# A change to a kernel

A Trainium2 kernel in raw Bass. Each change is traced through the code before it is run; then its result is given, and at the end why.

## The inputs

From the reference program:

~~~python
kernel_name = 'mk_lm_tower_d1_tok_ids4096_r4_ae824a'
~~~

The reference program's inputs, by name, type and shape:

~~~text
x: int32 [4, 1024]
mask_BS_i1_0: int32 [4, 1024]
mask_BS_i0_1: int32 [4, 1024]
L0_tok_weight: float32 [8000, 1024]
L0_tok_lora_A_cl: float32 [8000, 128]
L0_tok_lora_B_cl: float32 [128, 1024]
L0_tok_lora_A_lm: float32 [8000, 128]
L0_tok_lora_B_lm: float32 [128, 1024]
L0_tok_lora_A_cl_prime: float32 [8000, 128]
L0_tok_lora_B_cl_prime: float32 [128, 1024]
L0_attn_Wq: float32 [1024, 1024]
L0_attn_Wk: float32 [256, 1024]
L0_attn_Wv: float32 [256, 1024]
L0_attn_Wo: float32 [1024, 1024]
L0_ffn_up: float32 [16, 64, 256]
L0_ffn_down: float32 [16, 256, 64]
L0_ffn_perm: int32 [1024]
~~~

## The kernel

This version passes the check below. Parts that the changes do not touch are left out, as marked.

~~~python
import concourse.bass as bass
from concourse import mybir
from contextlib import ExitStack
F32 = mybir.dt.float32
F32R = mybir.dt.float32r
I32 = mybir.dt.int32
ALU = mybir.AluOpType
ACT = mybir.ActivationFunctionType
AX_X = mybir.AxisListType.X
P = 128
B, S, D = 4, 1024, 1024
V, R = 8000, 128
NH, NKV = 32, 8
HD = D // NH
GQ = NH // NKV
T = S // P
KT = D // P
H = S // 2
FH, FD, FM = 16, 64, 256
MT = 2 + NKV
SCALE = float(HD) ** -0.5
EPS = 1e-5
NEG = -3.0e38
C_B, C_V, C_M, C_O, C_U, NCHUNK = 0, 4, 6, 16, 24, 28
# ... lines 25 to 27 left out
PIECES = [(qt, kh, j) for qt in range(T) for kh in range(qt // 4 + 1) for j in range(GQ)]
NPIECE = len(PIECES)
FIRST = 4 * GQ
USES = [("P", k) for k in range(FIRST + 2)] + [("T", 0)] + [("P", k) for k in range(FIRST + 2, NPIECE)] + [("T", 1)]
# ... lines 32 to 37 stand in the diff
    q0 = max(H * qh, P * kt)
    return q0, H * (qh + 1) - q0
def uses_of(n):
    first = sum(SPREAD[:n])
    return list(range(first, first + SPREAD[n]))
def piece_width(k):
    qt, kh, _ = PIECES[k]
# ... lines 45 to 47 left out
def program(nc, ids, mask1, mask0, table_w, table_a1, table_a23, chunks, down, cos, sin, perm_up, perm_down, out):
    with ExitStack() as ctx:
        def sb(name, shape, dt=F32):
            return ctx.enter_context(nc.sbuf_tensor(name, shape, dt))
        def sem(name):
            return ctx.enter_context(nc.semaphore(name))
        qk_dram = nc.dram_tensor("qk_dram", (2, MT * P, S), F32, kind="Internal").ap()
        y_dram = nc.dram_tensor("y_dram", (2 * D, S), F32, kind="Internal").ap()
        z_dram = nc.dram_tensor("z_dram", (D, S), F32, kind="Internal").ap()
        m_dram = nc.dram_tensor("m_dram", (2, 2, 2, FIRST, P), F32, kind="Internal").ap()
        h = sb("h", [P, T, D])
        x_hi = sb("x_hi", [P, KT, S], F32R)
        x_lo = sb("x_lo", [P, KT, S], F32R)
        ring = sb("ring", [P, 8, 1024], F32R)
        kst = sb("kst", [P, 2, S], F32R)
        work = sb("work", [P, 3, GQ, H])
        v_all = sb("v_all", [P, T, NKV * HD])
        vg = sb("vg", [P, 2, T, HD])
# ... lines 66 to 76 stand in the diff
        stats = sb("stats", [P, T, 2, 6])
        mv = sb("mv", [P, T, 2])
        ve = sb("ve", [P, T])
        sd = sb("sd", [P, T])
        rstd = sb("rstd", [P, T])
        nwt = sb("nwt", [P, T])
        mx = sb("mx", [P, 2, GQ, T, 3])
        negm = sb("negm", [P, 2, 2, FIRST])
        m_hi = sb("m_hi", [FIRST, 2, P], F32R)
# ... lines 86 to 118 stand in the diff
        raw_in = [sem(f"raw_in{u}") for u in range(2)]
# ... lines 120 to 126 stand in the diff
        emb_ps = sem("emb_ps")
        h_set = sem("h_set")
        st_set = sem("st_set")
        mv_set = sem("mv_set")
        ln_ve = sem("ln_ve")
        ln_sd = sem("ln_sd")
        ln_nw = sem("ln_nw")
        y_set = sem("y_set")
        y_ps = sem("y_ps")
        y_hi = sem("y_hi")
        y_lo = sem("y_lo")
        v_ps = sem("v_ps")
        v_set = sem("v_set")
# ... lines 140 to 164 left out
        o_lo = sem("o_lo")
        op_ps = sem("op_ps")
# ... lines 167 to 179 stand in the diff
        f_set = sem("f_set")
        stored = sem("stored")
# ... lines 182 to 187 left out
        @block.sync
        def _(sp):
# ... lines 190 to 197 stand in the diff
                sp.dma_start(raw[:, u, :], chunks[bass.ds(c, 1), :, :].rearrange("o p n -> (o p) n")).then_inc(raw_in[u], 16)
            def load_group(b, g, u, x):
                cols = slice(H * x, H * x + H)
                for row, half in ((0, 0), (1, 1), (2, 0)):
                    sp.dma_start(f32(ring[HD * row:HD * row + HD, 4 * u:4 * u + GQ, cols]),
                                 qk_dram[half, bass.ds((2 + g) * P, P), cols].rearrange("(j d) n -> d j n", d=HD)).then_inc(qk_in[u][x], 16)
# ... lines 204 to 206 left out
            def max_rows(gi, u, x):
                gate(mx_rd, gi * NUSE + USES.index(("T", x)) + 3)
                sp.dma_start(m_dram[0, u, x, :, :], f32(m_hi[:, x, :])).then_inc(m_st, 16)
                sp.dma_start(m_dram[1, u, x, :, :], f32(m_lo[:, x, :])).then_inc(m_st, 16)
                gate(m_st, (gi * 2 + x + 1) * 32)
# ... lines 212 to 221 stand in the diff
                        gate(p_lo, (b * MT + m) * 2 + hf + 3)
                        for x, src in ((0, r_hi), (1, r_lo)):
                            sp.dma_start(qk_dram[x, bass.ds(m * P, P), H * hf:H * hf + H], f32(src[:, hf, :])).then_inc(p_out[hf], 16)
# ... lines 225 to 232 left out
                for m in range(6, MT):
# ... lines 234 to 236 left out
                    if m == 8:
                        max_rows(b * NKV, 0, 0)
                for hf in range(2):
                    gate(p_out[hf], (b + 1) * (MT * 32) + 32)
# ... lines 241 to 246 stand in the diff
                    if ahead:
                        gate(st_ps, gi * NSTEP + 8)
                        load_group(b, g + 2, u, 0)
                        gate(st_ps, gi * NSTEP + NSTEP)
                        load_group(b, g + 2, u, 1)
                    max_rows(gi + 1, 1 - u, 1)
                with sp.Fori(0, 3) as gg:
# ... lines 254 to 263 stand in the diff
                with sp.Fori(0, T) as t:
                    gate(y_lo, (b * 2 + 1) * T + t + 3)
# ... lines 266 to 271 stand in the diff
                for x in range(4):
                    cols = slice(2 * P * x, 2 * P * x + 2 * P)
                    sp.dma_start(z_sb[:, :, cols], z_dram[:, cols].rearrange("(k p) n -> p k n", p=P)).then_inc(z_in[x], 16)
                with sp.Fori(0, T) as t:
# ... lines 276 to 282 stand in the diff
            pool.sem_inc(p_lo, 2)
            pool.sem_inc(o_lo, 2)
            pool.memset(ident[:], 0.0).then_inc(consts, 1)
# ... lines 286 to 292 left out
            pool.wait_ge(idx_ok, 1)
            def gate(s, value):
                pool.wait_ge(s, value)
                pool.sem_inc(gate_pool, 1)
# ... lines 297 to 317 stand in the diff
                def rotated_lo(m, hf):
                    gate(p_hi, (b * MT + m) * 2 + hf + 1)
                    pool.tensor_tensor(r_lo[:, hf, :], r_cos[:, hf, :], f32(r_hi[:, hf, :]), ALU.subtract).then_inc(p_lo, 1)
# ... lines 321 to 330 left out
                def group(g, u, first=False, last=False):
                    gi = b * NKV + g
                    for n in range(NSTEP):
                        if n in DIAG:
                            gate(e_set, gi * NSTEP + n + 2)
                            pool.affine_select(out=work[:, n % 3, :, 0:P], in_=work[:, n % 3, :, 0:P], compare_op=ALU.is_ge,
                                               fill=0.0, base=0, pattern=[[0, GQ], [1, P]], channel_multiplier=-1).then_inc(e_mask, 1)
                        if n == 2 and not first:
                            split_attn(g - 1, 1)
                        if n == 3 and not last:
                            if not first:
                                gate(o_ps, gi * 2)
# ... lines 343 to 348 stand in the diff
                    col = x_lo[:, bass.ds(g, 1), H * qh:H * qh + H].rearrange("p o n -> p (o n)")
                    src = x_hi[:, bass.ds(g, 1), H * qh:H * qh + H].rearrange("p o n -> p (o n)")
                    pool.tensor_tensor(col, attn[:, qh, :], f32(src), ALU.subtract).then_inc(o_lo, 1)
                gate(v_set, (b + 1) * T + 4)
                values(0, 0)
                group(0, 0, first=True)
                with pool.Fori(0, 3) as gg:
                    group(gg * 2 + 1, 1)
# ... lines 357 to 384 stand in the diff
            act.sem_inc(e_set, 1)
            act.sem_inc(gel_set, 2)
            def gate(s, value):
                act.wait_ge(s, value)
                act.sem_inc(gate_act, 1)
# ... lines 390 to 418 stand in the diff
                    act.activation(r_hi[:, hf, :], r_cos[:, hf, :], ACT.Copy).then_inc(p_hi, 1)
                with act.Fori(0, MT // 2 - 1) as mm:
                    for u in range(2):
                        rotated_hi(mm * 2 + u, 0)
                        gate(p_ps, (b * MT + mm * 2 + u + 1) * 2)
                        split_hi(b, mm + 4, 2 + u, u)
                        rotated_hi(mm * 2 + u, 1)
# ... lines 426 to 432 stand in the diff
                        act.wait_ge(st_ps, gi * NSTEP + n + 1)
                        act.activation(work[:, n % 3, :, 0:w], ps[:, 0:GQ, 0:w], ACT.Exp, scale=SCALE).then_inc(e_set, 1)
                        if n == 1 and not first:
# ... lines 436 to 441 stand in the diff
                                   attn[:, qh, :], ACT.Copy).then_inc(o_hi, 1)
                group(0, first=True)
# ... lines 444 to 465 stand in the diff
            dve.sem_inc(h_set, 2)
            dve.sem_inc(y_lo, 2)
            dve.sem_inc(p_out[0], 32)
            dve.sem_inc(p_out[1], 32)
            dve.sem_inc(mx_rd, 2)
# ... lines 471 to 474 left out
            def gate(s, value):
                dve.wait_ge(s, value)
                dve.sem_inc(gate_dve, 1)
            chain = [0]
            def link(ins):
# ... lines 480 to 548 stand in the diff
                    gate(p_ps, r + 1)
                    bank = ps[:, 2 * u + hf, :]
                    v.tensor_tensor(r_sin[:, hf, :], bank, sin_sb[:, H * hf:H * hf + H], ALU.mult).then_inc(p_sin, 1)
                    v.tensor_tensor(r_cos[:, hf, :], bank, cos_sb[:, H * hf:H * hf + H], ALU.mult).then_inc(p_cos, 1)
# ... lines 553 to 602 left out
                def group(g, u, first=False, last=False):
                    for n in range(NSTEP):
                        todo = [] if last else uses_of(n)
                        for k in todo[:2]:
                            maximum(g + 1, 1 - u, k)
                        if n == 1 and not first:
                            normalise_attn(g - 1, 1)
                        if n == 3 + LAG:
                            normalise_attn(g, 0)
                        for k in todo[2:]:
                            maximum(g + 1, 1 - u, k)
                group(0, 0, first=True)
                with dve.Fori(0, 3) as gg:
                    group(gg * 2 + 1, 1)
# ... lines 617 to 634 stand in the diff
                        gate(z_out[u], (b * (FH // 4) + pp // 2) * 16)
                    gate(dn_ps, b * (FH // 2) + pp + 1)
                    v.tensor_copy(d_out[:, u, :], ps[:, 4 + 2 * u:6 + 2 * u, :].rearrange("p a n -> p (a n)")).then_inc(dn_set, 1)
                with dve.Fori(0, T // 2) as tt:
                    for u in range(2):
# ... lines 640 to 646 stand in the diff
            def gate(s, value):
                pe.wait_ge(s, value)
                pe.sem_inc(gate_pe, 1)
# ... lines 650 to 704 stand in the diff
                    terms = [(l, rr) for k in range(KT) for l, rr in halves(
                        hi(2 + u)[:, P * k:P * k + P], lo(2 + u)[:, P * k:P * k + P],
                        x_hi[:, k, H * hf:H * hf + H], x_lo[:, k, H * hf:H * hf + H])]
                    for k, (l, rr) in enumerate(terms):
                        last = mm_(ps[:, 2 * u + hf, :], l, rr, start=k == 0, stop=k == len(terms) - 1)
# ... lines 710 to 775 left out
                def group(g, u, own, half, first=False, last=False):
                    for n in range(NSTEP):
                        todo = shares([] if last else uses_of(n), 4)
                        def maxima(k):
                            for x in todo[k]:
                                maximum(g + 1, 1 - u, x, half)
                        maxima(0)
                        scores(g, u, n, own)
                        before = (g, u, n - LAG) if n >= LAG else (g - 1, 1 - u, NSTEP + n - LAG)
                        maxima(1)
                        if n >= LAG or not first:
                            weighted(*before, False)
                            maxima(2)
                            weighted(*before, True)
                        else:
                            maxima(2)
                        maxima(3)
# ... lines 793 to 796 left out
                group(7, 1, 3, 4, last=True)
                for n in range(NSTEP - LAG, NSTEP):
# ... lines 799 to 832 stand in the diff
                    for hf in range(2):
                        for m in range(2):
                            for e in range(2):
                                w0 = ((2 * pp + e) * 2 + m) * FD
                                last = mm_(ps[FD * e:FD * e + FD, 4 + 2 * (pp % 2) + hf, :], down_sb[:, w0:w0 + FD],
# ... lines 838 to 862 left out
    wv = a["L0_attn_Wv"].T.reshape(2, 4, P, 256).transpose(0, 2, 1, 3).reshape(2, P, 1024)
# ... lines 864 to 870 left out
    inv = (np.float32(1.0) / np.float32(10000.0) ** (np.arange(0, HD, 2, dtype=np.float32) / np.float32(HD))).astype(np.float32)
    ang = np.outer(np.arange(S, dtype=np.float32), inv).astype(np.float32)
    cos = np.tile(np.repeat(np.cos(ang).T, 2, 0), (4, 1)).astype(np.float32)
    sin = (np.tile(np.repeat(np.sin(ang).T, 2, 0), (4, 1)) * np.tile(np.array([[1.0], [-1.0]]), (64, 1))).astype(np.float32)
    perm = a["L0_ffn_perm"].astype(np.int32) if a["L0_ffn_perm"].dtype != np.int32 else a["L0_ffn_perm"]
    perm_up = np.tile(perm.reshape(FH, FD), (1, 2)).T
    perm_down = perm.reshape(FH // 2, P).T
# ... lines 878 to 893 left out
~~~

## The check

Each version is built for the chip and then run in the instruction-level simulator with its race detector on. The run must end, and the outputs must be finite and agree with the reference within bounds. A version can fail by a data race, a semaphore race, a deadlock, NaN or inf, wrong values, a read of memory that it has not written, or a refusal by the build. The simulator fills memory that was never written with NaN and refuses most reads of bytes that still belong to an earlier tile. The race detector takes semaphore waits and drains, with what follows from them, as order. Queue order serves between TensorE's matmuls and transposes, except in the row-tile case below; on another engine it does not order a compute instruction's write after an earlier compute instruction's read, whatever the distance. It also counts as data races, when nothing orders them, two engines on one PSUM bank and 32-partition quadrant, reads included; two matmuls from different row tiles of one tiling mode into one bank and quadrant; and two Pool instructions in which different Q7 cores both read or both write the same 16 partitions, the cores being counted from each operand's start partition. A wait on an engine's compute instruction covers its earlier compute instructions. Most reads of SBUF or PSUM bytes last written under another tensor's name are refused, padding included.

## Change 1, to the kernel above

~~~diff
--- before.py
+++ after.py
@@ -32,6 +32,8 @@
 NUSE = len(USES)
 SPREAD = [6, 4, 3, 2, 5, 5, 5, 5, 5, 4, 3, 3]
 START = [[], []] + [list(range(NUSE * n // 6, NUSE * (n + 1) // 6)) for n in range(6)]
+V_BANKS = [0, 1, 4, 5]
+V_TURNS = {0: T - 2, 3: T - 1}
 LAG = 2
 def step_range(n):
     qh, kt = STEPS[n]
@@ -66,11 +68,11 @@
         raw = sb("raw", [P, 2, 1024])
         cos_sb = sb("cos_sb", [P, S])
         sin_sb = sb("sin_sb", [P, S])
-        a_rows = sb("a_rows", [P, 2, 3 * R])
         attn = sb("attn", [P, 2, H])
+        r_hi = sb("r_hi", [P, 2, H], F32R)
         rden = sb("rden", [P, H // HD, HD])
+        a_own = sb("a_own", [P, 2, 3 * R], F32R)
         rcol = sb("rcol", [P, H // HD, 1])
-        r_hi = sb("r_hi", [P, 2, H], F32R)
         ident = sb("ident", [P, P])
         causal = sb("causal", [P, P])
         ones = sb("ones", [P, HD])
@@ -86,33 +88,43 @@
         m_lo = sb("m_lo", [FIRST, 2, P], F32R)
         idx_raw = sb("idx_raw", [P, 3, B * T], I32)
         idx_neg = sb("idx_neg", [P, 3, B * T], I32)
-        idx_all = sb("idx_all", [P, B * T, 3], I32)
-        idx_now = sb("idx_now", [P, 2, 3], I32)
+        idx_all = sb("idx_all", [P, 3, B * T + T // 2], I32)
+        w_now = sb("w_now", [P, T], I32)
+        a_now = sb("a_now", [P, 2, 2, T // 2], I32)
         pu = sb("pu", [P, FH], I32)
-        pu_now = sb("pu_now", [P, 2, 1], I32)
         pd = sb("pd", [P, FH // 2], I32)
-        pd_now = sb("pd_now", [P, 2, 1], I32)
         ps = ctx.enter_context(nc.psum_tensor("ps", [P, 8, 512], F32))
         r_lo = attn[:].bitcast(F32R)
+        attn_flat = attn[:].rearrange("p u n -> p (u n)")
+        a_rows = [attn_flat[:, 0:3 * R], attn_flat[:, 3 * R:6 * R], rden[:].rearrange("p c i -> p (c i)")[:, 0:3 * R],
+                  vg[:].rearrange("p u t n -> p (u t n)")[:, 0:3 * R]]
+        a_t = [a_own[:], r_hi[:].rearrange("p u n -> p (u n)")[:, 0:6 * R].rearrange("p (x n) -> p x n", x=2)]
         flat = work[:].rearrange("p a j n -> p (a j n)")
-        w_rows = flat[:, 0:2048].rearrange("p (u n) -> p u n", u=2)
         y = flat[:, 2048:4096].rearrange("p (u n) -> p u n", u=2)
         r_cos = flat[:, 0:1024].rearrange("p (u n) -> p u n", u=2)
         r_sin = flat[:, 1024:2048].rearrange("p (u n) -> p u n", u=2)
         r_swap = flat[:, 2048:3072].rearrange("p (u n) -> p u n", u=2)
         gel = flat[:, 0:4096].rearrange("p (a m n) -> p a m n", a=4, m=2)
         d_out = flat[:, 4096:6144].rearrange("p (u n) -> p u n", u=2)
-        kflat = kst[:].rearrange("p u n -> p (u n)")
-        a_t = kflat[:, 0:1536].rearrange("p (u x n) -> p u x n", u=2, x=2)
+        b_w = ring[:, 0:6, :].rearrange("p a n -> p (a n)").rearrange("p (c x n) -> p c x n", c=4, x=2)
         down_sb = v_all[:].rearrange("p t n -> p (t n)")
         z_sb = x_hi[:].bitcast(F32)
         def hi(s):
             return ring[:, 2 * s, :]
         def lo(s):
             return ring[:, 2 * s + 1, :]
+        def slot(c):
+            if c < C_V:
+                return b_w[:, c, 0, :], b_w[:, c, 1, :], 768
+            if c == C_V + 1:
+                return kst[:, 0, :], kst[:, 1, :], 1024
+            s = {C_V: 3, C_M: 2, C_M + 1: 3}[c]
+            return hi(s), lo(s), 1024
         def f32(ap):
             return ap.bitcast(F32)
         loaded = sem("loaded")
+        tables_in = sem("tables_in")
+        pu_set = sem("pu_set")
         consts = sem("consts")
         idx_ok = sem("idx_ok")
         prep = sem("prep")
@@ -120,7 +132,8 @@
         w_hi = sem("w_hi")
         w_lo = sem("w_lo")
         idx_cp = sem("idx_cp")
-        gathered = [sem(f"gathered{u}") for u in range(2)]
+        w_in = [sem(f"w_in{u}") for u in range(4)]
+        a_in = [sem(f"a_in{u}") for u in range(4)]
         at_ps = sem("at_ps")
         at_hi = sem("at_hi")
         at_lo = sem("at_lo")
@@ -167,13 +180,11 @@
         op_set = sem("op_set")
         y_out = sem("y_out")
         down_in = sem("down_in")
-        pu_cp = sem("pu_cp")
-        t_in = [sem(f"t_in{u}") for u in range(2)]
+        t_in = [sem(f"t_in{u}") for u in range(4)]
         up_ps = sem("up_ps")
         gel_set = sem("gel_set")
         dn_ps = sem("dn_ps")
         dn_set = sem("dn_set")
-        pd_cp = sem("pd_cp")
         z_out = [sem(f"z_out{u}") for u in range(2)]
         z_in = [sem(f"z_in{x}") for x in range(4)]
         f_ps = sem("f_ps")
@@ -190,8 +201,8 @@
             def gate(s, value):
                 sp.wait_ge(s, value)
                 sp.sem_inc(gate_sp, 1)
-            for dst, src in ((idx_raw[:, 0, :], ids), (idx_raw[:, 1, :], mask1), (idx_raw[:, 2, :], mask0),
-                             (cos_sb[:], cos), (sin_sb[:], sin), (pu[:], perm_up), (pd[:], perm_down)):
+            sp.sem_inc(stored, 16 * T)
+            for dst, src in ((idx_raw[:, 0, :], ids), (idx_raw[:, 1, :], mask1), (idx_raw[:, 2, :], mask0)):
                 sp.dma_start(dst, src).then_inc(loaded, 16)
             def load_chunk(b, c, u):
                 gate(w_lo, b * NCHUNK + c + 1)
@@ -212,10 +223,13 @@
                 for half in range(2):
                     sp.dma_start(f32(ring[96 + half:97 + half, 4 * u:4 * u + GQ, H * x:H * x + H]),
                                  m_dram[half, u, x, :, :].rearrange("(o j t) n -> o j (t n)", o=1, j=GQ)).then_inc(m_in[x], 16)
+            for c in range(C_M):
+                load_chunk(0, c, c % 2)
+                if c == 1:
+                    for dst, src in ((cos_sb[:], cos), (sin_sb[:], sin), (pu[:], perm_up), (pd[:], perm_down)):
+                        sp.dma_start(dst, src).then_inc(tables_in, 16)
             with sp.Fori(0, B) as b:
-                for c in range(6):
-                    load_chunk(b, c, c % 2)
-                for c in range(6, 10):
+                for c in range(C_M, 10):
                     load_chunk(b, c, c % 2)
                 def store(m):
                     for hf in range(2):
@@ -241,6 +255,8 @@
                 for x in range(2):
                     load_group(b, 1, 1, x)
                 max_rows(b * NKV, 0, 1)
+                for c in range(16, 18):
+                    load_chunk(b, c, c % 2)
                 def group(g, u, ahead=True):
                     gi = b * NKV + g
                     max_rows(gi + 1, 1 - u, 0)
@@ -254,10 +270,10 @@
                     for u in range(2):
                         group(gg * 2 + u, u)
                 group(6, 0, ahead=False)
+                for c in range(18, 20):
+                    load_chunk(b, c, c % 2)
                 gate(o_ps, (b + 1) * (2 * NKV))
                 sp.dma_start(down_sb, down).then_inc(down_in, 16)
-                for c in range(18, 20):
-                    load_chunk(b, c, c % 2)
                 with sp.Fori(0, 4) as n:
                     for u in range(2):
                         load_chunk(b, n * 2 + u + 20, u)
@@ -266,6 +282,8 @@
                     for x, src in enumerate((x_hi, x_lo)):
                         sp.dma_start(y_dram[D * x:D * x + D, bass.ds(t * P, P)].rearrange("(k p) n -> p k n", p=P),
                                      f32(src[:, :, bass.ds(t * P, P)])).then_inc(y_out, 16)
+                for c in range(C_M):
+                    load_chunk(b + 1, c, c % 2)
                 gate(y_out, (b + 1) * (32 * T))
                 for u in range(2):
                     gate(z_out[u], (b + 1) * (16 * FH // 4))
@@ -276,7 +294,7 @@
                     gate(f_set, b * T + t + 3)
                     sp.dma_start(out[bass.ds((b * T + t) * P, P), :],
                                  h[:, bass.ds(t, 1), :].rearrange("p o n -> p (o n)")).then_inc(stored, 16)
-            sp.wait_ge(stored, 16 * B * T)
+            sp.wait_ge(stored, 16 * (B + 1) * T)
         @block.gpsimd
         def _(pool):
             pool.sem_inc(w_lo, 2)
@@ -297,21 +315,35 @@
             def split_lo(b, c, s, u):
                 gate(w_hi, b * NCHUNK + c + 1)
                 pool.tensor_tensor(lo(s), raw[:, u, :], f32(hi(s)), ALU.subtract).then_inc(w_lo, 1)
+            def first_lo(b, c):
+                dst_hi, dst_lo, n = slot(c)
+                gate(w_hi, b * NCHUNK + c + 1)
+                pool.tensor_tensor(dst_lo, raw[:, c % 2, 0:n], f32(dst_hi), ALU.subtract).then_inc(w_lo, 1)
+            def lora_rows(t):
+                u = t % 4
+                for dst, table, k in ((a_rows[u][:, 0:R], table_a1, 0), (a_rows[u][:, R:3 * R], table_a23, 1)):
+                    pool.indirect_dma_start(dst, None, table, bass.IndirectOffsetOnAxis(ap=a_now[:, t // 4, k, u:u + 1], axis=0)).then_inc(a_in[u], 16)
+            pool.tensor_copy(a_now[:, 0, :, :], idx_all[:, 1:3, 0:T // 2]).then_inc(idx_cp, 1)
+            pool.wait_ge(idx_cp, 1)
+            for t in range(4):
+                lora_rows(t)
+            for c in range(C_M):
+                first_lo(0, c)
             with pool.Fori(0, B) as b:
-                for c in range(4):
-                    split_lo(b, C_B + c, c, c % 2)
-                with pool.Fori(0, T // 2) as tt:
-                    for u in range(2):
-                        n = b * T + tt * 2 + u
-                        gate(h_set, n + 1)
-                        pool.tensor_copy(idx_now[:, u, :], idx_all[:, bass.ds(n, 1), :].rearrange("p o i -> p (o i)")).then_inc(idx_cp, 1)
-                        gate(idx_cp, n + 1)
-                        for k, (dst, table, rows) in enumerate(((w_rows[:, u, :], table_w, V), (a_rows[:, u, 0:R], table_a1, V),
-                                                               (a_rows[:, u, R:3 * R], table_a23, V))):
-                            pool.indirect_dma_start(dst, None, table, bass.IndirectOffsetOnAxis(ap=idx_now[:, u, k:k + 1], axis=0)).then_inc(gathered[u], 16)
-                for c, s in ((4, 0), (5, 1), (6, 2), (7, 3)):
-                    split_lo(b, c, s, c % 2)
-                gate(emb_ps, (b + 1) * T)
+                pool.tensor_copy(w_now[:], idx_all[:, 0, bass.ds(b * T, T)]).then_inc(idx_cp, 1)
+                pool.tensor_copy(a_now[:, 1, :, :], idx_all[:, 1:3, bass.ds(b * T + T // 2, T // 2)]).then_inc(idx_cp, 1)
+                gate(idx_cp, b * 3 + 3)
+                gate(stored, (b + 1) * (16 * T))
+                for t in range(T):
+                    if t >= 4:
+                        gate(h_set, b * T + t - 4 + 3)
+                    pool.indirect_dma_start(h[:, t, :], None, table_w, bass.IndirectOffsetOnAxis(ap=w_now[:, t:t + 1], axis=0)).then_inc(w_in[t % 4], 16)
+                    if t < 4:
+                        gate(at_ps, b * T + t + 1)
+                        lora_rows(t + 4)
+                for c in (C_M, C_M + 1):
+                    first_lo(b, c)
+                gate(v_ps, (b + 1) * T)
                 gate(w_lo, b * NCHUNK + 8 + 2)
                 pool.memset(f32(kst[96:98, :, :]), 1.0).then_inc(k_ones, 1)
                 gate(k_ones, b + 1)
@@ -343,6 +375,9 @@
                             values(g + 1, 1 - u)
                         if n == 8:
                             split_attn(g, 0)
+                        if last and n in (5, 6):
+                            c = C_O + n - 5
+                            split_lo(b, c, n - 5, c % 2)
                 def split_attn(g, qh):
                     k = (b * NKV + g) * 2 + qh
                     gate(o_hi, k + 1)
@@ -357,28 +392,35 @@
                     group(gg * 2 + 2, 0)
                 group(7, 1, last=True)
                 split_attn(7, 1)
-                for c in range(16, 20):
+                for c in range(18, 20):
                     split_lo(b, c, c - 16, c % 2)
                 with pool.Fori(0, 2) as nn:
                     for k in range(4):
                         split_lo(b, nn * 4 + 20 + k, k, k % 2)
                 gate(y_out, (b + 1) * (32 * T))
-                def gather(hh, u):
-                    pool.tensor_copy(pu_now[:, u, :], pu[:, bass.ds(hh, 1)]).then_inc(pu_cp, 1)
-                    gate(pu_cp, b * FH + hh + 1)
-                    pool.indirect_dma_start(f32(kst[:, u, :]), None, y_dram, bass.IndirectOffsetOnAxis(ap=pu_now[:, u, :], axis=0)).then_inc(t_in[u], 16)
-                for u in range(2):
-                    gather(u, u)
+                pool.wait_ge(pu_set, 1)
+                pool.tensor_copy(a_now[:, 0, :, :], idx_all[:, 1:3, bass.ds((b + 1) * T, T // 2)]).then_inc(idx_cp, 1)
+                gate(idx_cp, b * 3 + 4)
+                def gather(hh):
+                    pool.indirect_dma_start(f32(x_lo[:, hh % 4, :]), None, y_dram, bass.IndirectOffsetOnAxis(ap=pu[:, hh:hh + 1], axis=0)).then_inc(t_in[hh % 4], 16)
+                for hh in range(4):
+                    gather(hh)
                 for pp in range(FH // 2):
-                    for u in range(2):
-                        if pp < FH // 2 - 1:
-                            gate(up_ps, b * (2 * FH) + (2 * pp + u) * 2 + 2)
-                            gather(2 * pp + 2 + u, u)
+                    for hh in (2 * pp, 2 * pp + 1):
+                        if hh + 4 < FH:
+                            gate(up_ps, b * (2 * FH) + hh * 2 + 2)
+                            gather(hh + 4)
+                    if 2 <= pp < 6:
+                        lora_rows(pp - 2)
+                    for c in {3: (0,), 5: (1,), 6: (2,), 7: (3,)}.get(pp, ()):
+                        first_lo(b + 1, c)
                     gate(dn_set, b * (FH // 2) + pp + 3)
-                    pool.tensor_copy(pd_now[:, pp % 2, :], pd[:, pp:pp + 1]).then_inc(pd_cp, 1)
-                    gate(pd_cp, b * (FH // 2) + pp + 1)
-                    pool.indirect_dma_start(z_dram, bass.IndirectOffsetOnAxis(ap=pd_now[:, pp % 2, :], axis=0),
+                    pool.indirect_dma_start(z_dram, bass.IndirectOffsetOnAxis(ap=pd[:, pp:pp + 1], axis=0),
                                             d_out[:, pp % 2, :], None).then_inc(z_out[pp % 2], 16)
+                for c in range(C_V, C_M):
+                    first_lo(b + 1, c)
+            for u in range(4):
+                pool.wait_ge(a_in[u], (2 * B + 1) * 32)
         @block.scalar
         def _(act):
             act.sem_inc(v_set, 4)
@@ -390,29 +432,40 @@
             def split_hi(b, pair, s, u):
                 gate(raw_in[u], (b * (NCHUNK // 2) + pair + 1) * 16)
                 act.activation(hi(s), raw[:, u, :], ACT.Copy).then_inc(w_hi, 1)
-            def layernorm(b, which):
-                act.wait_ge(ln_ve, b * 2 + which + 1)
-                act.activation(sd[:], ve[:], ACT.Sqrt).then_inc(ln_sd, 1)
-                with act.Fori(0, T // 2) as tt:
-                    for u in range(2):
-                        t = tt * 2 + u
-                        gate(y_ps, (b * 2 + which) * T + t + 1)
-                        act.activation(x_hi[:, :, bass.ds(t * P, P)],
-                                       ps[:, 4 + 2 * u:6 + 2 * u, :].rearrange("p a (k n) -> p (a k) n", n=P), ACT.Copy).then_inc(y_hi, 1)
+            def first_hi(b, c):
+                dst_hi, _, n = slot(c)
+                gate(raw_in[c % 2], (b * (NCHUNK // 2) + c // 2 + 1) * 16)
+                act.activation(dst_hi, raw[:, c % 2, 0:n], ACT.Copy).then_inc(w_hi, 1)
+            def root(ln, t):
+                gate(ln_ve, ln * T + t + 1)
+                act.activation(sd[:, t:t + 1], ve[:, t:t + 1], ACT.Sqrt).then_inc(ln_sd, 1)
+            def stream_hi(ln, t, pair):
+                gate(y_ps, ln * T + t + 1)
+                act.activation(x_hi[:, :, P * t:P * t + P], ps[:, pair:pair + 2, :].rearrange("p a (k n) -> p (a k) n", n=P), ACT.Copy).then_inc(y_hi, 1)
+            for c in range(C_M):
+                first_hi(0, c)
             with act.Fori(0, B) as b:
-                for c in range(4):
-                    split_hi(b, c // 2, c, c % 2)
-                with act.Fori(0, T // 2) as tt:
-                    for u in range(2):
-                        act.wait_ge(at_ps, b * T + tt * 2 + u + 1)
-                        act.activation(a_t[:, u, 0, :], ps[:, u, 0:3 * R], ACT.Copy).then_inc(at_hi, 1)
+                def lora_hi(t):
+                    act.wait_ge(at_ps, b * T + t + 1)
+                    act.activation(a_t[t % 2][:, 0, :], ps[:, t % 2, 0:3 * R], ACT.Copy).then_inc(at_hi, 1)
+                ln = b * 2
+                lora_hi(0)
+                for t in range(T):
+                    if t < T - 1:
+                        lora_hi(t + 1)
+                    if t >= 1:
+                        root(ln, t - 1)
+                    if t >= 2:
+                        stream_hi(ln, t - 2, 6)
+                root(ln, T - 1)
                 act.wait_ge(emb_ps, (b + 1) * T)
-                for c in range(4, 8):
-                    split_hi(b, c // 2, c - 4, c % 2)
-                layernorm(b, 0)
+                first_hi(b, C_M)
                 for t in range(T):
                     act.wait_ge(v_ps, b * T + t + 1)
-                    act.activation(v_all[:, t, :], ps[:, 4 + t % 4, 0:NKV * HD], ACT.Copy).then_inc(v_set, 1)
+                    act.activation(v_all[:, t, :], ps[:, V_BANKS[t % 4], 0:NKV * HD], ACT.Copy).then_inc(v_set, 1)
+                    if t in V_TURNS:
+                        stream_hi(ln, V_TURNS[t], 6)
+                first_hi(b, C_M + 1)
                 def rotated_hi(m, hf):
                     gate(p_add, (b * MT + m) * 2 + hf + 1)
                     act.wait_ge(p_out[hf], (b * MT + m + 1) * 32)
@@ -426,7 +479,7 @@
                 for u in range(2):
                     rotated_hi(MT - 2 + u, 0)
                     rotated_hi(MT - 2 + u, 1)
-                def group(g, first=False):
+                def group(g, first=False, last=False):
                     gi = b * NKV + g
                     for n in range(NSTEP):
                         w = step_range(n)[1]
@@ -436,6 +489,8 @@
                             attn_hi(g - 1, 1)
                         if n == 7:
                             attn_hi(g, 0)
+                        if last and n in (4, 5):
+                            split_hi(b, C_O // 2, n - 4, n - 4)
                 def attn_hi(g, qh):
                     gate(o_nm, (b * NKV + g) * 2 + qh + 2)
                     act.activation(x_hi[:, bass.ds(g, 1), H * qh:H * qh + H].rearrange("p o n -> p (o n)"),
@@ -444,22 +499,33 @@
                 with act.Fori(0, 3) as gg:
                     group(gg * 2 + 1)
                     group(gg * 2 + 2)
-                group(7)
+                group(7, last=True)
                 attn_hi(7, 1)
                 gate(st_ps, (b + 1) * (NKV * NSTEP))
-                for c in range(16, 20):
+                for c in range(18, 20):
                     split_hi(b, c // 2, c - 16, c % 2)
                 with act.Fori(0, 2) as nn:
                     for k in range(4):
                         gate(op_ps, (b * 4 + nn * 2 + k // 2 + 1) * T)
                         split_hi(b, nn * 2 + 10 + k // 2, k, k % 2)
-                layernorm(b, 1)
+                ln = b * 2 + 1
+                for t in range(T + 2):
+                    if t < T:
+                        root(ln, t)
+                    if t >= 2:
+                        stream_hi(ln, t - 2, 4 + 2 * (t % 2))
                 for hh in range(FH):
+                    for c, done in {5: ((0, 3),), 9: ((1, 7),), 12: ((2, 11),), 13: ((3, 11),)}.get(hh, ()):
+                        gate(up_ps, b * (2 * FH) + 2 * done + 2)
+                        first_hi(b + 1, c)
                     for hf in range(2):
                         act.wait_ge(up_ps, b * (2 * FH) + 2 * hh + hf + 1)
                         if hh >= 2 and hf == 0:
                             act.wait_ge(dn_ps, b * (FH // 2) + hh // 2)
                         act.activation(gel[:, 2 * (hh % 2) + hf, :, :], ps[:, 2 * hf:2 * hf + 2, :], ACT.Gelu).then_inc(gel_set, 1)
+                gate(up_ps, (b + 1) * (2 * FH))
+                first_hi(b + 1, C_V)
+                first_hi(b + 1, C_V + 1)
         @block.vector
         def _(dve):
             v = nc.vector
@@ -480,69 +546,66 @@
                 chain[0] += 1
                 ins.then_inc(prep, 1)
                 dve.wait_ge(prep, chain[0])
-            dve.wait_ge(loaded, 7 * 16)
+            dve.wait_ge(loaded, 3 * 16)
             link(v.memset(mx[:], NEG))
             link(v.tensor_tensor(idx_raw[:, 1, :], idx_raw[:, 1, :], idx_raw[:, 0, :], ALU.mult))
             link(v.tensor_tensor(idx_raw[:, 2, :], idx_raw[:, 2, :], idx_raw[:, 0, :], ALU.mult))
             link(v.tensor_scalar(idx_neg[:], idx_raw[:], 0, V, ALU.is_lt, ALU.mult))
             link(v.tensor_tensor(idx_raw[:], idx_raw[:], idx_neg[:], ALU.add))
-            link(v.tensor_scalar(idx_all[:].rearrange("p n i -> p i n"), idx_raw[:], 0, V - 1, ALU.max, ALU.min))
-            link(v.tensor_scalar(pu[FD:P, :], pu[FD:P, :], D, None, ALU.add))
+            link(v.memset(idx_all[:, :, B * T:B * T + T // 2], 0))
+            v.tensor_scalar(idx_all[:, :, 0:B * T], idx_raw[:], 0, V - 1, ALU.max, ALU.min).then_inc(idx_ok, 1)
+            dve.wait_ge(tables_in, 4 * 16)
+            v.tensor_scalar(pu[FD:P, :], pu[FD:P, :], D, None, ALU.add).then_inc(pu_set, 1)
             dve.wait_ge(consts, 5)
-            dve.sem_inc(idx_ok, 1)
-            def tile_stats(t):
+            def tile_stats(ln, t):
+                n = ln * T + t
                 for k in range(2):
-                    v.bn_stats(out=stats[:, bass.ds(t, 1), k, :].rearrange("p o n -> p (o n)"),
-                               in_=h[:, bass.ds(t, 1), H * k:H * k + H].rearrange("p o n -> p (o n)")).then_inc(st_set, 1)
-            def layernorm(b, which):
-                ln = b * 2 + which
-                gate(st_set, (ln + 1) * (2 * T))
+                    v.bn_stats(out=stats[:, t, k, :], in_=h[:, t, H * k:H * k + H]).then_inc(st_set, 1)
+                gate(st_set, n * 2 + 2)
+                v.bn_aggr(out=mv[:, t, :], in_=stats[:, t, :, :].rearrange("p k s -> p (k s)")).then_inc(mv_set, 1)
+                gate(mv_set, n + 1)
+                v.tensor_scalar(ve[:, t:t + 1], mv[:, t, 1:2], EPS, None, ALU.add).then_inc(ln_ve, 1)
+            def normalise(ln, t):
+                n = ln * T + t
+                one, inv, nw = ve[:, t:t + 1], rstd[:, t:t + 1], nwt[:, t:t + 1]
+                gate(ln_sd, n + 1)
+                v.reciprocal(inv, sd[:, t:t + 1]).then_inc(ln_nw, 1)
+                gate(ln_nw, n * 4 + 1)
+                v.scalar_tensor_tensor(nw, inv, inv, one, ALU.mult, ALU.mult).then_inc(ln_nw, 1)
+                gate(ln_nw, n * 4 + 2)
+                v.tensor_scalar(nw, nw, -0.5, 1.5, ALU.mult, ALU.add).then_inc(ln_nw, 1)
+                gate(ln_nw, n * 4 + 3)
+                v.tensor_tensor(inv, inv, nw, ALU.mult).then_inc(ln_nw, 1)
+                gate(ln_nw, n * 4 + 4)
+                v.tensor_scalar(y[:, t % 2, :], h[:, t, :], mv[:, t, 0:1], inv, ALU.subtract, ALU.mult).then_inc(y_set, 1)
+            def stream_lo(ln, t, pair):
+                gate(y_hi, ln * T + t + 1)
+                cols = slice(P * t, P * t + P)
+                v.tensor_tensor(x_lo[:, :, cols], ps[:, pair:pair + 2, :].rearrange("p a (k n) -> p (a k) n", n=P),
+                                f32(x_hi[:, :, cols]), ALU.subtract).then_inc(y_lo, 1)
+            with dve.Fori(0, B) as b:
+                def lora_lo(t):
+                    u = t % 2
+                    gate(at_hi, b * T + t + 1)
+                    v.tensor_tensor(a_t[u][:, 1, :], ps[:, u, 0:3 * R], f32(a_t[u][:, 0, :]), ALU.subtract).then_inc(at_lo, 1)
+                lora_lo(0)
+                lora_lo(1)
                 for t in range(T):
-                    v.bn_aggr(out=mv[:, t, :], in_=stats[:, t, :, :].rearrange("p k s -> p (k s)")).then_inc(mv_set, 1)
-                gate(mv_set, (ln + 1) * T)
-                v.tensor_scalar(ve[:], mv[:, :, 1], EPS, None, ALU.add).then_inc(ln_ve, 1)
-                gate(ln_sd, ln + 1)
-                v.reciprocal(rstd[:], sd[:]).then_inc(ln_nw, 1)
-                gate(ln_nw, ln * 5 + 1)
-                v.tensor_tensor(nwt[:], rstd[:], rstd[:], ALU.mult).then_inc(ln_nw, 1)
-                gate(ln_nw, ln * 5 + 2)
-                v.tensor_tensor(nwt[:], nwt[:], ve[:], ALU.mult).then_inc(ln_nw, 1)
-                gate(ln_nw, ln * 5 + 3)
-                v.tensor_scalar(nwt[:], nwt[:], -0.5, 1.5, ALU.mult, ALU.add).then_inc(ln_nw, 1)
-                gate(ln_nw, ln * 5 + 4)
-                v.tensor_tensor(rstd[:], rstd[:], nwt[:], ALU.mult).then_inc(ln_nw, 1)
-                gate(ln_nw, ln * 5 + 5)
-                def normalise(t, u):
-                    gate(y_lo, ln * T + t + 1)
-                    v.tensor_scalar(y[:, u, :], h[:, bass.ds(t, 1), :].rearrange("p o n -> p (o n)"),
-                                    mv[:, bass.ds(t, 1), 0:1].rearrange("p o n -> p (o n)"), rstd[:, bass.ds(t, 1)],
-                                    ALU.subtract, ALU.mult).then_inc(y_set, 1)
-                def split(t, u):
-                    gate(y_hi, ln * T + t + 1)
-                    cols = bass.ds(t * P, P)
-                    v.tensor_tensor(x_lo[:, :, cols], ps[:, 4 + 2 * u:6 + 2 * u, :].rearrange("p a (k n) -> p (a k) n", n=P),
-                                    f32(x_hi[:, :, cols]), ALU.subtract).then_inc(y_lo, 1)
-                normalise(0, 0)
-                normalise(1, 1)
-                with dve.Fori(0, T // 2 - 1) as tt:
-                    for u in range(2):
-                        split(tt * 2 + u, u)
-                        normalise(tt * 2 + u + 2, u)
-                split(T - 2, 0)
-                split(T - 1, 1)
-            with dve.Fori(0, B) as b:
-                with dve.Fori(0, T // 2) as tt:
-                    for u in range(2):
-                        n = b * T + tt * 2 + u
-                        gate(at_hi, n + 1)
-                        v.tensor_tensor(a_t[:, u, 1, :], ps[:, u, 0:3 * R], f32(a_t[:, u, 0, :]), ALU.subtract).then_inc(at_lo, 1)
-                        gate(emb_ps, n + 1)
-                        v.scalar_tensor_tensor(h[:, bass.ds(tt * 2 + u, 1), :].rearrange("p o n -> p (o n)"),
-                                               ps[:, 2 + 2 * u:4 + 2 * u, :].rearrange("p a n -> p (a n)"), 2.0, w_rows[:, u, :],
-                                               ALU.mult, ALU.add).then_inc(h_set, 1)
-                        gate(h_set, n + 3)
-                        tile_stats(tt * 2 + u)
-                layernorm(b, 0)
+                    n = b * T + t
+                    gate(w_in[t % 4], (b * 2 + t // 4 + 1) * 16)
+                    gate(emb_ps, n + 1)
+                    pair = 2 + 2 * (t % 2)
+                    v.scalar_tensor_tensor(h[:, t, :], ps[:, pair:pair + 2, :].rearrange("p a n -> p (a n)"), 2.0, h[:, t, :],
+                                           ALU.mult, ALU.add).then_inc(h_set, 1)
+                    gate(h_set, n + 3)
+                    tile_stats(b * 2, t)
+                    if t + 2 < T:
+                        lora_lo(t + 2)
+                    if t >= 2:
+                        stream_lo(b * 2, t - 2, 6)
+                    normalise(b * 2, t)
+                for t in (T - 2, T - 1):
+                    stream_lo(b * 2, t, 6)
                 def rotate(m, u, hf):
                     r = (b * MT + m) * 2 + hf
                     gate(p_lo, r + 1)
@@ -617,18 +680,22 @@
                     group(gg * 2 + 2, 0)
                 group(7, 1, last=True)
                 normalise_attn(7, 1)
-                def add_output(n, t):
+                def add_output(n, t, bank):
                     cols = h[:, t, bass.ds(n * 256, 256)]
                     gate(op_ps, (b * 4 + n) * T + t + 1)
-                    v.tensor_tensor(cols, ps[:, t, 0:256], cols, ALU.add).then_inc(op_set, 1)
+                    v.tensor_tensor(cols, ps[:, bank, 0:256], cols, ALU.add).then_inc(op_set, 1)
                 with dve.Fori(0, 3) as n:
                     for t in range(T):
-                        add_output(n, t)
+                        add_output(n, t, t)
                 for t in range(T):
-                    add_output(3, t)
+                    add_output(3, t, t % 4)
                     gate(op_set, (b * 4 + 3) * T + t + 1 + 8)
-                    tile_stats(t)
-                layernorm(b, 1)
+                    tile_stats(b * 2 + 1, t)
+                    if t >= 2:
+                        stream_lo(b * 2 + 1, t - 2, 4 + 2 * (t % 2))
+                    normalise(b * 2 + 1, t)
+                for t in (T - 2, T - 1):
+                    stream_lo(b * 2 + 1, t, 4 + 2 * (t % 2))
                 for pp in range(FH // 2):
                     u = pp % 2
                     if pp >= 2:
@@ -640,7 +707,6 @@
                         row = h[:, bass.ds(tt * 2 + u, 1), :].rearrange("p o n -> p (o n)")
                         gate(f_ps, b * T + tt * 2 + u + 1)
                         v.tensor_tensor(row, ps[:, 2 * u:2 * u + 2, :].rearrange("p a n -> p (a n)"), row, ALU.add).then_inc(f_set, 1)
-                gate(stored, (b + 1) * (16 * T))
         @block.tensor
         def _(pe):
             mm_ = nc.tensor.matmul
@@ -650,55 +716,58 @@
             pe.wait_ge(consts, 5)
             def halves(lhs_hi, lhs_lo, rhs_hi, rhs_lo):
                 return ((lhs_hi, rhs_hi), (lhs_lo, rhs_hi), (lhs_hi, rhs_lo))
-            def layernorm(ln):
-                with pe.Fori(0, T // 2) as tt:
-                    for u in range(2):
-                        n = ln * T + tt * 2 + u
-                        pe.wait_ge(y_set, n + 1)
-                        pe.wait_ge(y_lo, n + 1)
-                        for k in range(KT):
-                            last = nc.tensor.transpose(ps[:, 4 + 2 * u + k // 4, P * (k % 4):P * (k % 4) + P], y[:, u, P * k:P * k + P], ident[:])
-                        last.then_inc(y_ps, 1)
+            def turn_stream(ln, t, pair, ahead):
+                n = ln * T + t
+                pe.wait_ge(y_set, n + 1)
+                pe.wait_ge(y_lo, n + 3 - ahead)
+                for k in range(KT):
+                    last = nc.tensor.transpose(ps[:, pair + k // 4, P * (k % 4):P * (k % 4) + P], y[:, t % 2, P * k:P * k + P], ident[:])
+                last.then_inc(y_ps, 1)
             with pe.Fori(0, B) as b:
-                gate(w_lo, b * NCHUNK + 4 + 2)
-                def turn_rows(tt, u):
-                    pe.wait_ge(gathered[u], (b * (T // 2) + tt + 1) * 48)
+                def turn_rows(t):
+                    pe.wait_ge(a_in[t % 4], (b * 2 + t // 4 + 1) * 32)
                     for k in range(3):
-                        last = nc.tensor.transpose(ps[:, u, R * k:R * k + R], a_rows[:, u, R * k:R * k + R], ident[:])
+                        last = nc.tensor.transpose(ps[:, t % 2, R * k:R * k + R], a_rows[t % 4][:, R * k:R * k + R], ident[:])
                     last.then_inc(at_ps, 1)
-                def embed(tt, u):
-                    n = b * T + tt * 2 + u
+                def embed(t):
+                    u = t % 2
+                    n = b * T + t
                     pe.wait_ge(at_lo, n + 1)
                     pe.wait_ge(h_set, n + 1)
                     for c in range(4):
                         dst = ps[:, 2 + 2 * u + c // 2, 256 * (c % 2):256 * (c % 2) + 256]
                         terms = [(l, r) for k in range(3) for l, r in halves(
-                            a_t[:, u, 0, R * k:R * k + R], a_t[:, u, 1, R * k:R * k + R],
-                            hi(c)[:, 256 * k:256 * k + 256], lo(c)[:, 256 * k:256 * k + 256])]
+                            a_t[u][:, 0, R * k:R * k + R], a_t[u][:, 1, R * k:R * k + R],
+                            b_w[:, c, 0, 256 * k:256 * k + 256], b_w[:, c, 1, 256 * k:256 * k + 256])]
                         for k, (l, r) in enumerate(terms):
                             last = mm_(dst, l, r, start=k == 0, stop=k == len(terms) - 1)
                     last.then_inc(emb_ps, 1)
-                turn_rows(0, 0)
-                with pe.Fori(0, T // 2 - 1) as tt:
-                    turn_rows(tt, 1)
-                    embed(tt, 0)
-                    turn_rows(tt + 1, 0)
-                    embed(tt, 1)
-                turn_rows(T // 2 - 1, 1)
-                embed(T // 2 - 1, 0)
-                embed(T // 2 - 1, 1)
-                layernorm(b * 2)
-                pe.wait_ge(y_lo, (b * 2 + 1) * T + 2)
-                pe.wait_ge(h_set, (b + 1) * T + 2)
-                pe.wait_ge(w_lo, b * NCHUNK + 6 + 2)
+                pe.wait_ge(f_set, b * T + 1)
+                turn_rows(0)
+                pe.wait_ge(f_set, b * T + 2)
+                pe.wait_ge(w_lo, b * NCHUNK + C_V + 2)
                 for t in range(T):
+                    if t < T - 1:
+                        turn_rows(t + 1)
+                    embed(t)
+                    if t >= 2:
+                        turn_stream(b * 2, t - 2, 6, 1)
+                pe.wait_ge(w_lo, b * NCHUNK + C_M + 2)
+                for t in range(T):
+                    if t == 2:
+                        pe.wait_ge(h_set, (b + 1) * T + 2)
+                    pe.wait_ge(y_lo, b * 2 * T + t + 3)
                     pe.wait_ge(v_set, b * T + t + 1)
+                    wv = ((hi(3), lo(3)), (kst[:, 0, :], kst[:, 1, :]))
                     terms = [(l, r) for k in range(KT) for l, r in halves(
                         x_hi[:, k, P * t:P * t + P], x_lo[:, k, P * t:P * t + P],
-                        hi(k // 4)[:, 256 * (k % 4):256 * (k % 4) + 256], lo(k // 4)[:, 256 * (k % 4):256 * (k % 4) + 256])]
+                        *(w[:, 256 * (k % 4):256 * (k % 4) + 256] for w in wv[k // 4]))]
                     for k, (l, r) in enumerate(terms):
-                        last = mm_(ps[:, 4 + t % 4, 0:256], l, r, start=k == 0, stop=k == len(terms) - 1)
+                        last = mm_(ps[:, V_BANKS[t % 4], 0:256], l, r, start=k == 0, stop=k == len(terms) - 1)
                     last.then_inc(v_ps, 1)
+                    if t in V_TURNS:
+                        turn_stream(b * 2, V_TURNS[t], 6, 1)
+                gate(v_set, b * T + 6 + 4)
                 def projection(m, u, hf, uses=()):
                     r = (b * MT + m) * 2 + hf
                     pe.wait_ge(p_lo, r + 1)
@@ -799,34 +868,39 @@
                     weighted(7, 1, n, False)
                     weighted(7, 1, n, True)
                 gate(o_lo, (b + 1) * (2 * NKV) + 2)
-                with pe.Fori(0, 2) as nn:
-                    for nu in range(2):
-                        n = nn * 2 + nu
-                        pe.wait_ge(w_lo, b * NCHUNK + C_O + n * 2 + 2 + 2)
-                        for t in range(T):
-                            pe.wait_ge(op_set, (b * 4 + n) * T + t + 1)
-                            terms = [(l, r) for k in range(KT) for l, r in halves(
-                                x_hi[:, k, P * t:P * t + P], x_lo[:, k, P * t:P * t + P],
-                                hi(2 * nu + k // 4)[:, 256 * (k % 4):256 * (k % 4) + 256],
-                                lo(2 * nu + k // 4)[:, 256 * (k % 4):256 * (k % 4) + 256])]
-                            for k, (l, r) in enumerate(terms):
-                                last = mm_(ps[:, t, 0:256], l, r, start=k == 0, stop=k == len(terms) - 1)
-                            last.then_inc(op_ps, 1)
-                gate(op_set, (b + 1) * 32 + 8)
-                layernorm(b * 2 + 1)
+                def output(n, nu, t, bank, read):
+                    pe.wait_ge(op_set, (b * 4 + n) * T + read)
+                    terms = [(l, r) for k in range(KT) for l, r in halves(
+                        x_hi[:, k, P * t:P * t + P], x_lo[:, k, P * t:P * t + P],
+                        hi(2 * nu + k // 4)[:, 256 * (k % 4):256 * (k % 4) + 256],
+                        lo(2 * nu + k // 4)[:, 256 * (k % 4):256 * (k % 4) + 256])]
+                    for k, (l, r) in enumerate(terms):
+                        last = mm_(ps[:, bank, 0:256], l, r, start=k == 0, stop=k == len(terms) - 1)
+                    last.then_inc(op_ps, 1)
+                for n in range(3):
+                    pe.wait_ge(w_lo, b * NCHUNK + C_O + n * 2 + 2 + 2)
+                    for t in range(T):
+                        output(n, n % 2, t, t, t + 1)
+                pe.wait_ge(w_lo, b * NCHUNK + C_O + 6 + 2 + 2)
+                for t in range(T):
+                    output(3, 1, t, t % 4, t + 1 if t < 4 else t + 5)
+                    if t >= 2:
+                        turn_stream(b * 2 + 1, t - 2, 4 + 2 * (t % 2), 2)
+                for t in (T - 2, T - 1):
+                    turn_stream(b * 2 + 1, t, 4 + 2 * (t % 2), 2)
                 pe.wait_ge(y_lo, (b * 2 + 2) * T + 2)
                 pe.wait_ge(down_in, (b + 1) * 16)
                 pe.wait_ge(w_lo, b * NCHUNK + NCHUNK + 2)
                 for pp in range(FH // 2):
                     for e in range(2):
                         hh = 2 * pp + e
-                        pe.wait_ge(t_in[e], (b * (FH // 2) + pp + 1) * 16)
+                        pe.wait_ge(t_in[hh % 4], (b * (FH // 4) + hh // 4 + 1) * 16)
                         for hf in range(2):
                             pe.wait_ge(gel_set, b * (2 * FH) + 2 * hh + hf + 1)
                             for m in range(2):
                                 w0 = FM * (hh % 4) + P * m
                                 for k, w in enumerate((hi(hh // 4), lo(hh // 4))):
-                                    last = mm_(ps[:, 2 * hf + m, :], w[:, w0:w0 + P], kst[:, e, H * hf:H * hf + H], start=k == 0, stop=k == 1)
+                                    last = mm_(ps[:, 2 * hf + m, :], w[:, w0:w0 + P], x_lo[:, hh % 4, H * hf:H * hf + H], start=k == 0, stop=k == 1)
                             last.then_inc(up_ps, 1)
                     pe.wait_ge(dn_set, b * (FH // 2) + pp + 1)
                     pe.wait_ge(gel_set, b * (2 * FH) + 4 * pp + 4 + 2)
~~~

### Trace

1. The hunks in order.
   - Constants: `V_BANKS`, `V_TURNS`.
   - SBUF: `a_own` is new. `a_rows` now views `attn`, `rden` and `vg`; `a_t[1]` views `r_hi`; `idx_all` is 36 wide; `w_now` and `a_now` are new; `b_w` views ring rows 0 to 5; `slot(c)` maps chunks, with chunk 5 in `kst`.
   - Semaphores: `tables_in`, `pu_set`, `w_in[4]`, `a_in[4]`, `t_in[4]`; `stored` is pre-incremented by 128.
   - SP: chunks 0-5 load ahead; chunks 16-19 move earlier.
   - Pool: embedding rows gather into `h`, LoRA rows are prefetched, up-gathers go into `x_lo`, and chunks 16 and 17 are split inside group 7.
   - ACT: layernorm becomes per-tile `root` and `stream_hi`.
   - DVE: per-tile stats, `normalise` and `stream_lo`.
   - PE: `turn_stream` is interleaved with embed, V and the last output slice; V uses banks 0, 1, 4, 5.

2. Do the new views fit? `b_w` takes 4*2*768 = 6144 elements, exactly six ring rows of 1024. `r_hi` gives 768 of its 1024, `rden` 384 of 512, `vg` 384 of 512. The last index slice in `idx_all` starts at 32 and ends at 36, zeroed by the new memset. All fit.

3. Does `idx_cp` count right? One increment comes before the loop, then two at each batch top (3b+3) and one in the FFN (3b+4). Both gates match. `a_in[u]` ends at 32 + 4*64 = 288, which is `(2*B+1)*32`.

4. Does `stored` hold? SP adds 128 first, so Pool's gate for b=0 passes at once. For b=1, 256 needs all eight stores. The final wait is 640 = 128 + 4*128. The removed DVE gate is covered by Pool's gate, since DVE then waits on `w_in`.

5. Can the embed pipeline stall? PE at t=2 issues `turn_rows(3)`, `embed(2)`, `turn_stream(0)`. The stream needs `y_set` 0, so ACT's `root(0)`, which ACT issues at its t=1 after `lora_hi(2)`; `turn_rows(2)` is in PE's t=1. At t=3, `turn_stream(1)` needs `stream_lo(0)`, which DVE runs at t=2 after `lora_lo(4)`, and `turn_rows(4)` stands at the head of PE's t=3. At t=7, `turn_stream(5)` needs `stream_lo(4)`, in DVE's t=6. The loop moves.

6. Do V banks clash with earlier readers? Banks 0 and 1 held transposes already consumed under `at_lo`. Banks 4 and 5 held embed 7, and `wait_ge(h_set, (b+1)*T+2)` stands at t=2, before bank 4. Streams 6 and 7 use banks 6 and 7; `y_lo` at n+2 means the previous stream was read. Before projections, `v_set` b*T+10 means six tiles were copied, which frees banks 0 and 1.

7. Are FFN slots overwritten too soon? Chunk 0 of the next batch covers rows 0-1 and waits for hh=3; chunk 1 covers rows 1-2 and waits for hh=7; chunks 2 and 3 cover rows 3-5 and wait for hh=11. Up weights for head hh lie in rows 2*(hh//4) and the next one. Each `done` value suffices.

8. Chunks 16 and 17 in group 7: ring rows 0-3 belonged to group 6. ACT at n=4 has passed `st_ps` for group 7, which covers PE's earlier reads. SP's load of 18 waits for `w_lo` = b*28+19, meaning chunk 16 was split; Pool does that at n=5. Closed.

9. The output projection, n=3. PE banks: for t<4, `op_set` at (4b+3)*8+t+1 with 8 preset means slice 2 of tile t was read. For t=4 the wait is (4b+3)*8+9, so slice 3 tile 0 was read. Stream 0 takes banks 4 and 5; `y_set` comes from DVE after all slice-2 adds. The banks are sound.

10. Does ACT reach `root` in time for that interleave? The unchanged lines before ACT's second layernorm are `with act.Fori(0, 2) as nn: for k in range(4): gate(op_ps, (b * 4 + nn * 2 + k // 2 + 1) * T)` and then `split_hi(...)`. For b=0:
    - nn=0, k=0,1: `op_ps` >= 8.
    - nn=0, k=2,3: `op_ps` >= 16.
    - nn=1, k=0,1: `op_ps` >= 24.
    - nn=1, k=2,3: `op_ps` >= 32.
    Only after those does ACT run `root(ln, 0)`, which makes `ln_sd`.

11. PE for b=0, n=3: `op_ps` stands at 24 after three slices. `output(3,1,0,...)`, t=1 and t=2 bring it to 27. Then, since t>=2, `turn_stream(b*2+1, 0, 4, 2)` waits `y_set` >= 1*8+0+1 = 9. The first layernorm gave 8. The ninth comes from DVE's `normalise(1, 0)`, whose first line is `gate(ln_sd, n + 1)` with n=8, so `ln_sd` >= 9. ACT alone increments `ln_sd`, in `root(1, 0)`.

12. Can anything else raise `op_ps` to 32? Its increments are `last.then_inc(op_ps, 1)` in PE's `output`; DVE's own `gate(op_ps, (b*4+n)*T+t+1)` would let it add tiles that were not computed if the semaphore were preset, so no preset fits. Tiles 3 to 7 lie behind `turn_stream(0)` in PE's queue. MATMULs stay in program order on TensorE, per the Trainium skill's TensorE page, and a blocked wait holds what follows it. ACT's queue is strict FIFO by the same page, so `root` cannot pass the gate.

13. The cycle: PE at t=2 waits for `y_set` 9; DVE waits for `ln_sd` 9; ACT waits for `op_ps` 32; PE stands at 27. It occurs in batch 0 whatever the timing. The old code issued all eight tiles of slice 3 before its layernorm, so the ACT gate was then satisfiable.

14. Weighing: views, counts and banks closed in the printed lines, and no earlier fault appeared. The stall in the first batch is certain on every schedule. The forecast is a run that never ends, with PE, DVE and ACT waiting on each other in the last output slice.

Verdict before the run: it deadlocks (chance of passing: 3 in 100).

### Result

The version failed with a data race.

~~~text
RaceCondition: Single-core race (core 0)
READ(raw) without proper synchronization with prior op WRITE(raw) that updates raw_in0 to 176, but this READ only waited on raw_in0 >= 160. The prior op is SDMA packets on HWDGE queue of SP (qSPDynamicHW) engines 0,1,2,3,4,5,6,7,8,9,10,11,12,13,14,15 (#227 on engine 0).
Prior Instruction I-615 :  SP DMACopy out=[dt.float32@raw_set:[[2048, 128], [1, 1024]]] in=[dt.float32@chunks_dram_set+2359296:[[1024, 128], [1, 1024]]] queue=qSPDynamicHW mode=Copy oob_is_err=True cce_op=AluOpType.bypass single_packet=False ant_dge_precooked=True  update:S[raw_in0]+=16
Current Instruction I-2233 : ACT Activation out=[dt.float32r@ring_set+4096:[[8192, 128], [1, 1024]]] in=[dt.float32@raw_set:[[2048, 128], [1, 1024]], 0, 1, 0] func=ActivationFunctionType.Copy  update:S[w_hi]++1
~~~

## Trying a fix

The write is the load of chunk 18: 2359296 is 18 * 131072. It brings `raw_in0` to 176. Even chunks 0 to 18 are ten loads and should end at 160, which ACT's `split_hi` awaits. One even chunk was loaded twice. The old version showed no load of 16 or 17, yet split both, so a left-out SP line, likely beside `store(m)`, already issues them. The added `range(16, 18)` loop repeats them; chunk 17 has the same slip on `raw_in1`. With the `raw_in` waits kept, a repair must load each chunk once; only the added loop is printed. Steps 10 to 13 also hold: ACT's `op_ps` gate at 32 stands before `root(ln, 0)`, while PE stops at 27. Chunks 26 and 27 can keep that gate and must be split after the layernorm loop.

~~~diff
--- before.py
+++ after.py
@@ -256,6 +256,4 @@
                     load_group(b, 1, 1, x)
                 max_rows(b * NKV, 0, 1)
-                for c in range(16, 18):
-                    load_chunk(b, c, c % 2)
                 def group(g, u, ahead=True):
                     gi = b * NKV + g
@@ -505,8 +503,7 @@
                 for c in range(18, 20):
                     split_hi(b, c // 2, c - 16, c % 2)
-                with act.Fori(0, 2) as nn:
-                    for k in range(4):
-                        gate(op_ps, (b * 4 + nn * 2 + k // 2 + 1) * T)
-                        split_hi(b, nn * 2 + 10 + k // 2, k, k % 2)
+                for k in range(6):
+                    gate(op_ps, (b * 4 + k // 2 + 1) * T)
+                    split_hi(b, 10 + k // 2, k % 4, k % 2)
                 ln = b * 2 + 1
                 for t in range(T + 2):
@@ -515,4 +512,7 @@
                     if t >= 2:
                         stream_hi(ln, t - 2, 4 + 2 * (t % 2))
+                for k in range(6, 8):
+                    gate(op_ps, (b * 4 + k // 2 + 1) * T)
+                    split_hi(b, 10 + k // 2, k % 4, k % 2)
                 for hh in range(FH):
                     for c, done in {5: ((0, 3),), 9: ((1, 7),), 12: ((2, 11),), 13: ((3, 11),)}.get(hh, ()):
~~~

Chunk 18 becomes the tenth load on its semaphore, so 160 counts it. The eight late splits keep their order, slots and gates; only 26 and 27 come later, and PE, DVE and the y stores need neither within layernorm. SP's next-batch load of chunk 0 waits for 26, which is then split. The remaining risk is another hidden race among the many new aliases, or a left-out load placed otherwise. Passing is more likely than not. Chance of passing: 68 in 100.

The patched version passed the check.

The pass confirms one load per chunk. The SP hunk was never run alone, so the need for the two ACT hunks rests on the recount; no chip ran the patched version. Both faults are cured. ACT now splits 26 and 27 after its second layernorm. The "must" for that place was too strict: the splits could also stand inside its loop, after the last `root`. That the kept loads of 16 and 17 stand beside `store(m)` is a guess.

## Why change 1 failed

A wait on a counted DMA semaphore names a transfer only if each earlier increment is one that the count assumes. Before the change each chunk was loaded once. The Trainium skill's DMA page says only the full increment shows landed data, so a chip could split stale bytes too.

For the second fault: a wait must not stand ahead, in its queue, of work that its own increments need. Formerly PE issued all eight tiles of slice 3 before its layernorm.

The trace in hindsight. Step 1 went wrong: "chunks 16-19 move earlier". Only `for c in range(18, 20)` moves; `range(16, 18)` has a plus line and no minus line. Step 8 then tested the `w_lo` gates and ring rows but never counted `raw_in`. `NCHUNK` = 28 and the wait `(b * (NCHUNK // 2) + pair + 1) * 16` assume 14 loads per buffer in each batch.

The deadlock of steps 10 to 13 recounts correctly, but the race stopped the run before it. Step 14's "no earlier fault appeared" was therefore false, and so was its forecast that the run would show the deadlock. The patched version does not have it: the splits before `root` ask `op_ps` for at most 24 in batch 0, and the two that ask for 32 follow the layernorm loop.

To carry over. When a change adds a load on a counted DMA semaphore, pair it with a removed load or raise the later wait values by its increment for each time it has run, and recount increments per buffer against each consumer's wait value; an unmatched one lets every later wait pass at least one transfer early.
